# A change to a kernel

A Trainium2 kernel in raw Bass. Each change is traced through the code before it is run; then its result is given, and at the end why.

## The inputs

From the reference program:

~~~python
kernel_name = 'mk_pixart_seq_d1_seqx_r8_99ff40'
~~~

The reference program's inputs, by name, type and shape:

~~~text
x: float32 [8, 256, 128]
cond_1024: float32 [8, 128]
ctx_768: float32 [8, 1601, 96]
L0_xcond_ln1_w: float32 [128]
L0_xcond_ln1_b: float32 [128]
L0_xcond_g1_w: float32 [128, 128]
L0_xcond_g1_b: float32 [128]
L0_xcond_b1_w: float32 [128, 128]
L0_xcond_b1_b: float32 [128]
L0_xcond_ln2_w: float32 [128]
L0_xcond_ln2_b: float32 [128]
L0_xcond_g2_w: float32 [128, 128]
L0_xcond_g2_b: float32 [128]
L0_xcond_b2_w: float32 [128, 128]
L0_xcond_b2_b: float32 [128]
L0_xcond_sa_wq: float32 [128, 1024]
L0_xcond_sa_wkv: float32 [128, 2048]
L0_xcond_sa_wo: float32 [1024, 128]
L0_xcond_sa_bo: float32 [128]
L0_xcond_ca_lnc_w: float32 [96]
L0_xcond_ca_lnc_b: float32 [96]
L0_xcond_ca_wq: float32 [128, 1024]
L0_xcond_ca_wkv: float32 [96, 2048]
L0_xcond_ca_wo: float32 [1024, 128]
L0_xcond_ca_bo: float32 [128]
L0_xcond_ff_w1: float32 [128, 512]
L0_xcond_ff_b1: float32 [512]
L0_xcond_ff_w2: float32 [512, 128]
L0_xcond_ff_b2: float32 [128]
~~~

## The kernel

This version passes the check below. Parts that the changes do not touch are left out, as marked.

~~~python
from contextlib import ExitStack
import concourse.bass as bass
import numpy as np
from concourse import mybir
F32 = mybir.dt.float32
F32R = mybir.dt.float32r
ALU = mybir.AluOpType
ACT = mybir.ActivationFunctionType
AX = mybir.AxisListType
D = 128
DH = 64
PAIR = 2 * DH
N = 256
W = 2 * N
EPS = 1e-5
SCALE = DH ** -0.5
UNROLL = 4
# ... lines 18 to 24 stand in the diff
        self.lead = max(by for order in orders for _, _, by in order)
        self.lag = -min(by for order in orders for _, _, by in order)
        self.xuses = [w for w in self.pe if w[0] in xuses]
    @staticmethod
    def word(text):
        what, by = text.split("+") if "+" in text else (text, "0")
        name = what.rstrip("0123456789")
# ... lines 32 to 38 stand in the diff
        cuts = list(range(0, keys, chunk))
        self.chunks = [(a, b - a) for a, b in zip(cuts, cuts[1:] + [keys])]
        self.vgroups = [list(range(a, min(a + 4, len(self.tiles)))) for a in range(0, len(self.tiles), 4)]
        self.width = keys + keys % 2
    def unit_of(self, key):
        return (key - 1) // (2 * self.tile)
    def chunk_of(self, c):
        last = self.tiles[self.units[c][-1]]
        return max(k for k, (a, _) in enumerate(self.chunks) if a < sum(last))
def block_kernel(nc, xT_in, cT_in, ctx_in, cols_in, cols96_in, ada_in, packs, w1_in, w2_in,
# ... lines 49 to 52 left out
    DC = cols96_in.shape[0]
# ... lines 54 to 60 left out
    LNC = 512
    NLN = T // LNC
# ... lines 63 to 82 stand in the diff
        def sb(name, shape, dt=F32):
            return ctx.enter_context(nc.sbuf_tensor(name, shape, dt))
        def sem(name):
            return ctx.enter_context(nc.semaphore(name))
        xT = sb("xT", [D, T])
        ainT = sb("ainT", [D, T])
        ctxT_all = sb("ctxT_all", [D, CTX])
        cols = sb("cols", [D, cols_in.shape[1]])
        cols96 = sb("cols96", [DC, 2])
        condT = sb("condT", [D, B])
        mod = sb("mod", [D, 4, B])
        epsc = sb("epsc", [D, 1])
        warm = sb("warm", [D, 3])
        meanw = sb("meanw", [D, D])
        onesw = sb("onesw", [D, DH])
        ident = sb("ident", [D, D])
        rope = sb("rope", [PAIR, 2 * M])
        ropeq = sb("ropeq", [PAIR, 2 * N])
        kv_w = [sb(f"kv_w{i}", [D, 2 * PAIR]) for i in range(UNROLL)]
        q_w = [sb(f"q_w{i}", [D, PAIR]) for i in range(UNROLL)]
        o_w = [sb(f"o_w{i}", [PAIR, D]) for i in range(PAIRS)]
        select = sb("select", [D, GROUP, D])
        turned, swapped = ([sb(f"{name}{i}", [PAIR, W]) for i in range(SLOTS)]
                           for name in ("turned", "swapped"))
        QK = [sb(f"QK{i}", [PAIR, W]) for i in range(2)]
        qrotb = [sb(f"qrot{i}", [PAIR, N]) for i in range(2)]
        KH, KL = ([sb(f"{name}{i}", [PAIR, CROSS.width], F32R) for i in range(2)] for name in ("KH", "KL"))
        QH, QL = ([sb(f"{name}{i}", [PAIR, N], F32R) for i in range(UNROLL)] for name in ("QH", "QL"))
        MX = [sb(f"MX{i}", [PAIR, N], F32R) for i in range(2)]
        qturned, qswapped = ([sb(f"{name}{i}", [PAIR, N]) for i in range(2)] for name in ("qturned", "qswapped"))
        share = sb("share", [PAIR, D], F32R)
# ... lines 114 to 122 stand in the diff
        oTs = [sb(f"oTs{i}", [PAIR, N]) for i in range(PAIRS)]
        csq = [rope[:, i * CW:(i + 1) * CW].rearrange("p (t c) -> p t c", c=DC) for i in range(2)]
        ctree = sb("ctree", [D, 2 * CT, DC // 2])
        cmean, cstd = sb("cmean", [D, B * CT]), sb("cstd", [D, B * CT])
        S = [ctx.enter_context(nc.psum_tensor(f"S{i}", [D, 2, W], F32)) for i in range(2)]
        PB = [ctx.enter_context(nc.psum_tensor(f"PB{i}", [D, 512], F32)) for i in range(3)]
        OB = ctx.enter_context(nc.psum_tensor("OB", [D, 512], F32))
        SP, MP, KB, XB = S[0], S[1], PB[0:2], PB[2]
# ... lines 131 to 135 left out
        ff_out = [MP[:, 0, :], MP[:, 1, :], SP[:, 0, :], MP[:, 0, :]]
# ... lines 137 to 143 left out
        s_rows = sem("stack_rows_set")
# ... lines 145 to 153 left out
        class LayerNorm:
            def __init__(self, name, i, chunks, mean, var, spread, xc, sq, sd, rstd):
                self.i, self.chunks, self.split = i, chunks, len(chunks) == 1
                self.mean_bank, self.var_bank, self.spread_bank = mean, var, spread
                self.xc, self.sq = xc, sq
                self.rows, width = (2 * 32, N) if self.split else (32 * len(chunks), LNC)
                self.sd, self.rstd = sd[0:self.rows, 0:width], rstd[0:self.rows, 0:width]
                self.mean = sem(name + "_mean")
                self.centred = sem(name + "_centred")
                self.squared = sem(name + "_squared")
                self.var = sem(name + "_var")
                self.std = sem(name + "_std")
                self.inv = sem(name + "_inverse")
                self.cast = sem(name + "_broadcast")
                self.unit = sem(name + "_unit")
                self.done = sem(name + "_done")
            def x(self, k):
                return xT[:, self.chunks[k] * LNC:(self.chunks[k] + 1) * LNC]
        class ContextNorm:
            def __init__(self):
                self.load = [sem(f"ctx_loaded{b}") for b in range(B)]
                self.tree = sem("ctx_tree")
                self.mean = sem("ctx_mean")
                self.centred = sem("ctx_centred")
                self.squared = sem("ctx_squared")
                self.std = sem("ctx_std")
                self.inv = sem("ctx_inverse")
                self.unit = sem("ctx_unit")
                self.turned = sem("ctx_transposed")
                self.done = sem("ctx_done")
        class SelfSteps:
            def __init__(self, a):
                n = a.name
                self.w = [sem(f"{n}_weights_loaded{i}") for i in range(UNROLL)]
                self.wo = sem(n + "_wo_loaded")
                self.qk = sem(n + "_projected")
                self.t = sem(n + "_turned")
                self.c = sem(n + "_cosines")
                self.swap = [sem(f"{n}_swapped{i}") for i in range(SLOTS)]
                self.r = sem(n + "_rotated")
                self.h = sem(n + "_high")
                self.l = sem(n + "_low")
                self.v = sem(n + "_v_projected")
# ... lines 197 to 204 stand in the diff
                self.oe = sem(n + "_o_read")
                self.f = sem(n + "_fold")
                self.sum = sem(n + "_sum")
                self.inv = sem(n + "_sum_inverse")
                self.ot = sem(n + "_o_scaled")
                self.y = sem(n + "_y")
                self.added = sem(n + "_added")
        class CrossSteps:
            def __init__(self, a):
                n = a.name
                self.w = [sem(f"{n}_weights_loaded{i}") for i in range(UNROLL)]
                self.wo = [sem(f"{n}_wo_loaded{i}") for i in range(UNROLL)]
                self.qp = sem(n + "_q_projected")
                self.qt = sem(n + "_q_turned")
                self.qc = sem(n + "_q_cosines")
                self.qswap = [sem(f"{n}_q_swapped{i}") for i in range(2)]
                self.qa = sem(n + "_q_rotated")
                self.qh = sem(n + "_q_high")
                self.ql = sem(n + "_q_low")
                self.kp = sem(n + "_k_projected")
                self.kt = sem(n + "_k_turned")
                self.kc = sem(n + "_k_cosines")
                self.kswap = [sem(f"{n}_k_swapped{i}") for i in range(SLOTS)]
                self.ka = sem(n + "_k_rotated")
                self.kh = sem(n + "_k_high")
                self.kl = sem(n + "_k_low")
                self.vp = sem(n + "_v_projected")
                self.ve = sem(n + "_v_read")
# ... lines 233 to 240 stand in the diff
                self.acc = sem(n + "_acc")
                self.fold = sem(n + "_fold")
                self.oe = sem(n + "_o_read")
                self.sum = sem(n + "_sum")
                self.inv = sem(n + "_sum_inverse")
                self.ot = sem(n + "_o_scaled")
                self.y = sem(n + "_y")
                self.added = sem(n + "_added")
        all_chunks = list(range(NLN))
        p_halves = [PR[0][:, 0], PR[0][:, 1], PR[1][:, 0], PR[1][:, 1]]
        LN1 = LayerNorm("ln1", 0, all_chunks, [SP[:, 0], SP[:, 1], MP[:, 0], MP[:, 1]], XB, [SP[:, 0], SP[:, 1]], p_halves,
# ... lines 252 to 263 left out
        def run_steps(a, body, last=True):
            for j in range(-a.lead, STEPS + (a.lag if last else 0)):
                body(j)
        def times(J, n):
            return J * n
        def batch(J):
            return J // PAIRS
        def wait(eng, semaphore, value):
            if value > 0:
                eng.wait_ge(semaphore, value)
        def half(h):
            return slice(h * DH, (h + 1) * DH)
        a_ = CROSS
        NU, NK, NV = len(a_.units), len(a_.chunks), len(a_.vgroups)
        NM = 2 * NK - 1
        def in_order(order, do, ahead=()):
            def body(j):
                for what, k, by in order:
                    if 0 <= j + by < STEPS and (what, k, j + by) not in ahead:
                        do[what](j + by, k)
            return body
        def k_free(eng, J, c):
            wait(eng, x.s, times(J, NU) - 2 * NU + a_.unit_of(sum(a_.chunks[c])) + 1)
# ... lines 287 to 289 left out
        def q_free(eng, J):
            wait(eng, x.s, times(J, NU) - (UNROLL - 1) * NU)
        def P_of(J, c):
            return PR[(J * NU + c) % 4]
# ... lines 294 to 300 left out
            return Vb[J % 2][:, J % UNROLL // 2 * 2:J % UNROLL // 2 * 2 + 2, :]
        def added_up(J):
# ... lines 303 to 308 stand in the diff
            return a_.tiles[a_.units[c][0]][1], len(a_.units[c]) * N
        def q_bank(J):
            return MP[:, 0, 0:N] if J == 0 else XB[:, 0:N]
# ... lines 312 to 315 left out
        def last_step(words):
            def run(J, k):
                if J == STEPS - 1:
                    run_words(words[1][k], *words[0])
# ... lines 320 to 328 left out
                    run_words(what + str(k), *tables)
        def ahead(*orders):
# ... lines 331 to 336 stand in the diff
        RAMP_POOL = {63: "qa0"}, {63: "ql0"}
        def in_ramp(table, do):
            def run(J, _):
                if J in table:
                    run_ramp(table[J], do)
            return run
        def tokens(b):
            return ctxT_all[:, TOK + b * CW:TOK + (b + 1) * CW].rearrange("p (t c) -> p t c", c=DC)
        def over(stat, lo, hi):
            return stat[:, lo:hi].rearrange("p (t a) -> p t a", a=1).broadcast_to([D, hi - lo, DC])
# ... lines 347 to 359 left out
        def _(sp):
            for c in range(NLN):
                sp.dma_start(xT[:, c * LNC:(c + 1) * LNC], xT_in[:, c * LNC:(c + 1) * LNC]).then_inc(s_x[c], 16)
            for dst, source in ((condT, cT_in), (ada, ada_in), (cols, cols_in), (ropeq, rope_in[:, 2 * M:]),
                                (ident, ident_in)):
                sp.dma_start(dst[:], source).then_inc(s_const, 16)
            def self_weights(J, _):
                r = J % UNROLL
                kv, wq, _ = packs["sa"]
                wait(sp, z.v, J - UNROLL + 1)
                sp.dma_start(kv_w[r][:, :], kv[J % PAIRS]).then_inc(z.w[r], 16)
                sp.dma_start(q_w[r][:, :], wq[J % PAIRS]).then_inc(z.w[r], 16)
                for b in ((0, 1), (2, 3), (4,), (5,), (6,), (7,))[J] if J < 6 else ():
                    sp.dma_start(ctxT_all[:, TOK + b * CW:TOK + (b + 1) * CW], ctx_in[:, b * CW:(b + 1) * CW]
                                 ).then_inc(cx.load[b], 16)
            def self_swap(J, _):
                i = J % SLOTS
                wait(sp, z.t, J + 1)
                for k in range(2):
                    sp.dma_start(swapped[i][k::2, :], turned[i][1 - k::2, :]).then_inc(z.swap[i], 16)
                if J == B:
                    sp.dma_start(cols96[:], cols96_in).then_inc(s_cols, 16)
                if J == 2:
                    for pair in range(PAIRS):
                        sp.dma_start(o_w[pair][:, :], packs["sa"][2][pair]).then_inc(z.wo, 16)
                if ROPE <= J < ROPE + 4:
# ... lines 386 to 392 stand in the diff
                wait(sp, x.vp, times(J, NV) - (UNROLL - 1) * NV)
                if J < UNROLL:
                    wait(sp, z.v, STEPS - UNROLL + J + 1)
                sp.dma_start(kv_w[r][0:DC, :], kv[pair]).then_inc(x.w[r], 16)
                sp.dma_start(q_w[r][:, :], wq[pair]).then_inc(x.w[r], 16)
            def cross_out_weights(J, pair):
                r = J % UNROLL
                wait(sp, x.y, times(J, 1) - UNROLL + 1)
                if J < UNROLL:
                    wait(sp, z.y, B)
                sp.dma_start(o_w[r][:, :], packs["ca"][2][pair]).then_inc(x.wo[r], 16)
            def swap_q(J, _):
                i = J % 2
                wait(sp, x.qt, times(J, 1) + 1)
                for k in range(2):
                    sp.dma_start(qswapped[i][k::2, :], qturned[i][1 - k::2, :]).then_inc(x.qswap[i], 16)
            def swap_k(J, c):
                w = a_.chunks[c][1]
                wait(sp, x.kt, times(J, NK) + c + 1)
                if J == 0:
# ... lines 413 to 426 stand in the diff
            for c in range(NLN):
                sp.wait_ge(s_y, c + 1)
                sp.dma_start(outT[:, c * LNC:(c + 1) * LNC], xT[:, c * LNC:(c + 1) * LNC]
                             ).then_inc(s_out, 16)
            sp.wait_ge(s_out, 16 * NLN)
        @block.gpsimd
        def _(pool):
# ... lines 434 to 438 left out
            for k in range(GROUP):
                pool.memset(select[32 * k:32 * k + 1, k], 1.0).then_inc(s_sel, 1)
# ... lines 441 to 447 stand in the diff
                    "p (t a) -> p t a", a=1)
                if piece < 2:
                    b = 2 * g + piece
                    wait(pool, cx.tree, at)
                    if what == "sum":
# ... lines 453 to 457 left out
                    half = DC // 2
                    pool.tensor_tensor(ctree[:, piece * CT:(piece + 1) * CT, :], source[:, :, 0:half],
                                       source[:, :, half:DC], ALU.add).then_inc(cx.tree, 1)
# ... lines 461 to 500 left out
            def self_attention(do):
# ... lines 502 to 519 left out
                def fold(J, _):
                    P = PR[J % 4]
                    wait(pool, z.e, J + 1)
                    wait(pool, z.sum, J - 1)
# ... lines 524 to 526 left out
            def cross_words():
# ... lines 528 to 533 left out
                def low_q(J, _):
                    r = J % UNROLL
                    wait(pool, x.qh, times(J, 1) + 1)
# ... lines 537 to 539 left out
                def accumulate(J, c):
                    rows, w = rows_of(c)
                    acc = psum_acc[0:rows, :, 0:w]
                    wait(pool, x.e, times(J, NU) + c + 1)
                    if c == 1:
                        wait(pool, x.sum, times(J, 1))
                        pool.tensor_tensor(acc, P_of(J, 0)[0:rows], P_of(J, 1)[0:rows], ALU.add
                                           ).then_inc(x.acc, 2)
                    else:
                        if c < NU - 1:
                            wait(pool, x.acc, times(J, NU) + c)
                        else:
                            wait(pool, x.fold, times(J, 1) + 1)
                        pool.tensor_tensor(acc, acc, P_of(J, c)[0:rows, :, 0:w], ALU.add).then_inc(x.acc, 1)
                def fold(J, _):
                    wait(pool, x.acc, times(J, NU) + NU - 1)
                    rows = a_.tile
                    pool.tensor_tensor(psum_acc[0:rows, :, 0:N], psum_acc[0:rows, :, 0:N],
                                       psum_acc[0:rows, :, N:2 * N], ALU.add).then_inc(x.fold, 1)
# ... lines 559 to 566 left out
        def _(act):
            def copy(out, in_):
                return act.activation(out, in_, ACT.Copy)
            def norm(ln, by=""):
# ... lines 571 to 574 left out
                def root(_):
                    wait(act, ln.var, len(ln.chunks))
                    act.activation(ln.sd, ln.var_bank[0:ln.rows, 0:N if ln.split else LNC], ACT.Sqrt,
                                   bias=epsc[0:ln.rows, :]).then_inc(ln.std, 1)
# ... lines 579 to 587 left out
            def self_attention(do):
                def high_parts(J, _):
                    wait(act, z.r, J + 1)
                    wait(act, z.s, J - UNROLL + 1)
                    copy(high(J, 0, 0, W), QK[J % 2][:, :]).then_inc(z.h, 1)
                def read_v(J, _):
# ... lines 594 to 603 stand in the diff
                    wait(act, z.f, J - 3)
                    act.activation(PR[J % 4][:, :, :], SP[:, :, :], ACT.Exp, scale=SCALE).then_inc(z.e, 1)
                def read_o(J, _):
                    wait(act, z.pv, J + 1)
                    wait(act, z.ot, J - 1)
                    copy(oraws[J % 2][:, :], OB[:, 0:N]).then_inc(z.oe, 1)
                def context_squares(J, _):
                    in_ramp(RAMP_ACT, do)(J, 0)
# ... lines 612 to 630 left out
                def context_out(J, _):
                    if J in TURNS:
# ... lines 633 to 635 left out
                            act.wait_ge(s_cols, 16)
                        wait(act, cx.turned, TURNS[J] + 1)
# ... lines 638 to 644 stand in the diff
                def high_q(J, _):
                    wait(act, x.qa, times(J, 1) + 1)
                    q_free(act, J)
                    copy(QH[J % UNROLL][:, :], qrotb[J % 2][:, :]).then_inc(x.qh, 1)
                def high_k(J, c):
                    lo, w = a_.chunks[c]
# ... lines 651 to 653 left out
                    copy(KH[J % 2][:, lo:lo + w], KB[c % 2][:, 0:w]).then_inc(x.kh, 1)
                def read_v(J, g):
                    ts = a_.vgroups[g]
                    w = a_.tiles[ts[0]][1]
                    wait(act, x.vp, times(J, NV) + g + 1)
# ... lines 659 to 668 stand in the diff
                    wait(act, x.pv, times(J, NU) + c - 3)
                    wait(act, x.acc, times(J, NU) + c - 3)
                    act.activation(P_of(J, c)[0:rows, :, 0:w], SP[0:rows, :, 0:w], ACT.Exp, scale=SCALE
                                   ).then_inc(x.e, 1)
                def read_o(J, _):
# ... lines 674 to 686 stand in the diff
                def gelu(n):
                    f = n % FF
# ... lines 689 to 694 left out
                run_words("e3 out0 e4 out1 e5 out2 e6 g0 g1 oe0 g2 g3 g4 g5 g6 g7 bsquare0 g8 broot0 g9 g10 g11 bout0 "
# ... lines 696 to 698 left out
            act.wait_ge(s_set, 3)
            act.activation(warm[:, 0:1], epsc[:, :], ACT.Sqrt)
# ... lines 701 to 707 stand in the diff
        def _(dve):
            def adaln_vectors():
# ... lines 710 to 742 left out
            def self_attention(do):
                def turn(J, _):
                    i = J % SLOTS
                    wait(dve, z.qk, J + 1)
# ... lines 747 to 754 left out
                def rotate(J, _):
                    i = J % SLOTS
                    wait(dve, z.c, J + 1)
                    wait(dve, z.swap[i], J // SLOTS * 32 + 32)
                    wait(dve, z.l, J - 1)
# ... lines 760 to 767 stand in the diff
                    dve.reciprocal(XB[:, 0:N], XB[:, 0:N]).then_inc(z.inv, 1)
                def divide(J, _):
                    wait(dve, z.inv, J + 1)
                    wait(dve, z.oe, J + 1)
                    wait(dve, z.y, batch(J))
                    dve.tensor_tensor(oTs[J % PAIRS][:, :], oraws[J % 2][:, :], XB[:, 0:N], ALU.mult
                                      ).then_inc(z.ot, 1)
                def add(J, _):
                    if J % PAIRS == PAIRS - 1:
                        wait(dve, z.y, batch(J) + 1)
                        x_b = xT[:, batch(J) * N:batch(J) * N + N]
                        add_to_x(x_b, XB[:, 0:N], 8).then_inc(z.added, 1)
# ... lines 780 to 792 left out
                words = {"n": in_ramp(RAMP_DVE, do), "cn": context_inverse, "t": turn, "c": cosines, "r": rotate, "am": maximum,
# ... lines 794 to 796 left out
            def cross_words():
# ... lines 798 to 829 left out
                def low_k(J, c):
                    lo, w = a_.chunks[c]
                    wait(dve, x.kh, times(J, NK) + c + 1)
# ... lines 833 to 836 left out
                def reduce_max(J, u):
                    c, t = u // 2, u % 2
                    wait(dve, x.mp, times(J, NM) + u + 1)
                    if u == 0:
                        wait(dve, x.nm, times(J, 1))
                    w = a_.chunks[c][1]
                    if u == NM - 1:
                        dve.tensor_reduce(mxc[:, :, :, c].rearrange("p t h -> p h t"),
                                          MP[:, :, :].rearrange("p h (t n) -> p h t n", n=N)[:, :, :, 0:w], AX.X,
                                          ALU.max).then_inc(x.am, 1)
                    else:
# ... lines 848 to 855 stand in the diff
                    dve.reciprocal(XB[:, 0:N], XB[:, 0:N]).then_inc(x.inv, 1)
                def divide(J, _):
                    wait(dve, x.inv, times(J, 1) + 1)
                    wait(dve, x.oe, times(J, 1) + 1)
                    wait(dve, x.y, times(J, 1))
                    dve.tensor_tensor(oT[:, :], oraw[:, :], XB[:, 0:N], ALU.mult).then_inc(x.ot, 1)
                def add(J, _):
# ... lines 863 to 865 left out
                    add_to_x(x_b, XB[:, 0:N], 9 if J % PAIRS == 0 else None).then_inc(x.added, 1)
                do = {"qt": turn_q, "qc": cosines_q, "kt": turn_k, "kc": cosines_k, "ka": rotate_k, "kl": low_k,
                      "am": reduce_max, "nm": maximum, "rc": invert, "dv": divide, "ad": add}
                return do
            def cross(do, words):
                do["n"] = last_step(([norm(LN3)], ["centre0", "centre1 centre2", ""]))
                ramp = ("am0 zrc zdv am1 kl1 am2 centre0 ka2 centre1 kt3 kc3 kl2 am3 zad centre2 ka3 am4 kl3 am5 am6 nm "
# ... lines 873 to 885 left out
            words = self_attention(do)
            cross(do, words)
        @block.tensor
        def _(pe):
            def norm(ln, by=""):
# ... lines 891 to 901 left out
                def spread(k):
# ... lines 903 to 905 left out
                    for h in range(2) if ln.split else (k,):
                        part = bank[:, h * N:(h + 1) * N] if ln.split else bank[:, :]
# ... lines 908 to 914 stand in the diff
                uses = [w for w in first if w[0] in names and w[0::2] != ("q", 0)]
                for j in range(-a.lead, STEPS + a.lag):
                    uses += [(w, k, j + by) for w, k, by in a.xuses
                             if 0 <= j + by < STEPS and (w, k, j + by) not in first]
                return uses
            def x_free(uses, readers, J, word):
                for what, k, K in reversed(uses[:uses.index((*word, J))]):
                    semaphore, value = readers[what]
                    value = value(K, k)
                    if value is not None:
# ... lines 925 to 932 stand in the diff
                def project(J, _):
                    bank, x_b = KB[J % 2], ainT[:, batch(J) * N:batch(J) * N + N]
# ... lines 935 to 937 left out
                    wait(pe, z.ve, J - 1)
                    for part, weights in enumerate((q_w[J % UNROLL], kv_w[J % UNROLL])):
                        for h in range(2):
                            ins = pe.matmul(bank[half(h), part * N:(part + 1) * N], weights[:, half(h)], x_b,
                                            start=True, stop=True)
                    ins.then_inc(z.qk, 1)
                def project_v(J, _):
                    loaded(J)
                    wait(pe, z.r, J + 1)
                    for t in range(2):
                        at = batch(J) * N + t * D
                        for h in range(2):
                            ins = pe.matmul(KB[J % 2][half(h), t * PAIR:(t + 1) * PAIR],
                                            ainT[:, at + h * DH:at + (h + 1) * DH],
                                            kv_w[J % UNROLL][:, PAIR:2 * PAIR], start=True, stop=True)
                    ins.then_inc(z.v, 1)
                def max_scores(J, _):
                    wait(pe, z.h, J + 1)
                    wait(pe, z.am, J)
                    for t in range(2):
                        for h in range(2):
# ... lines 959 to 976 stand in the diff
                        terms = ((high(J, 1, lo, hi), high(J, 0, 0, N)), (low(J, 1, lo, hi), high(J, 0, 0, N)),
                                 (high(J, 1, lo, hi), low(J, 0, 0, N)), (share[:, :], MX[J % 2][:, :]))
                        for n, (keys, queries) in enumerate(terms):
                            for h in range(2):
                                ins = pe.matmul(SP[:, h, t * N:(t + 1) * N], keys[half(h)], queries[half(h)],
                                                start=(n == 0), stop=(n == len(terms) - 1))
                    ins.then_inc(z.s, 1)
                def transposes(J, _):
                    if J in TURNS:
                        b, g = TURNS[J] // CG, TURNS[J] % CG
                        wait(pe, cx.unit, 2 * b + 2)
                        wait(pe, z.oe, J)
# ... lines 989 to 993 left out
                    if J in FIRST:
                        wait(pe, z.oe, J)
                        wait(pe, z.added, 2)
                        first[FIRST[J]](0)
                def products(J, _):
                    wait(pe, z.oe, J)
# ... lines 1000 to 1002 left out
                    wait(pe, z.ve, J + 1)
# ... lines 1004 to 1009 left out
                def sums(J, _):
                    wait(pe, z.f, J + 1)
                    x_free(uses, readers, J, ("sum", 0))
                    for h in range(2):
                        ins = pe.matmul(XB[half(h), 0:N], onesw[:, :], added_up(J)[:, h, :], start=True, stop=True)
                    ins.then_inc(z.sum, 1)
                def output(J, _):
                    if J % PAIRS == PAIRS - 1:
                        wait(pe, z.wo, 16 * PAIRS)
                        wait(pe, z.ot, J + 1)
                        x_free(uses, readers, J, ("o", 0))
                        for p in range(PAIRS):
                            for h in range(2):
                                ins = pe.matmul(XB[half(h), 0:N], o_w[p][:, half(h)], oTs[p][:, :],
# ... lines 1024 to 1037 stand in the diff
                def project_q(J, _):
                    loaded(J)
                    if J == 0:
                        pe.wait_ge(LNF.done, 1)
                        wait(pe, z.am, STEPS)
                    else:
                        if J % (2 * PAIRS) == 0:
                            pe.wait_ge(LN2.done, J // (2 * PAIRS))
                        x_free(uses, readers, J, ("q", 0))
                    for h in range(2):
                        ins = pe.matmul(q_bank(J)[half(h), :], q_w[J % UNROLL][:, half(h)],
                                        ainT[:, batch(J) * N:batch(J) * N + N], start=True, stop=True)
                    ins.then_inc(x.qp, 1)
                def project_k(J, c):
# ... lines 1052 to 1055 left out
                    if J == 0 and c < 2:
                        wait(pe, z.ve, STEPS - 1 + c)
# ... lines 1058 to 1064 left out
                def project_v(J, g):
# ... lines 1066 to 1076 left out
                def max_scores(J, u):
                    (lo, w), last = a_.chunks[u // 2], u == NM - 1
                    w += w % 2
                    wait(pe, x.kh, times(J, NK) + u // 2 + 1)
                    wait(pe, x.am, times(J, NM) + u)
                    if u == 0:
                        wait(pe, x.qh, times(J, 1) + 1)
# ... lines 1084 to 1087 left out
                    for t in range(2) if last else (u % 2,):
                        for h in range(2):
                            at = t * N if last else 0
# ... lines 1091 to 1111 stand in the diff
                    for k, t in enumerate(a_.units[c]):
                        lo, w = a_.tiles[t]
                        terms = ((KH[i][:, lo:lo + w], QH[r]), (KL[i][:, lo:lo + w], QH[r]),
                                 (KH[i][:, lo:lo + w], QL[r]), (share[:, 0:w], MX[i]))
                        for n, (keys, queries) in enumerate(terms):
                            for h in range(2):
                                ins = pe.matmul(SP[0:w, h, k * N:(k + 1) * N], keys[half(h)], queries[half(h), :],
                                                start=(n == 0), stop=(n == len(terms) - 1))
                    ins.then_inc(x.s, 1)
                def products(J, c):
                    if c == 0:
                        wait(pe, x.oe, times(J, 1))
                        if J == 0:
                            wait(pe, LN2.std, 1)
                    wait(pe, x.ve, times(J, NV) + a_.units[c][-1] // 4 + 1)
                    wait(pe, x.e, times(J, NU) + c + 1)
# ... lines 1128 to 1134 left out
                def sums(J, _):
                    wait(pe, x.acc, times(J, NU) + NU)
                    x_free(uses, readers, J, ("sum", 0))
                    for h in range(2):
                        ins = pe.matmul(XB[half(h), 0:N], onesw[0:a_.tile, :], psum_acc[0:a_.tile, h, 0:N],
                                        start=True, stop=True)
                    ins.then_inc(x.sum, 1)
                def output(J, _):
                    r = J % UNROLL
                    wait(pe, x.wo[r], J // UNROLL * 16 + 16)
                    wait(pe, x.ot, times(J, 1) + 1)
                    x_free(uses, readers, J, ("o", 0))
                    for h in range(2):
# ... lines 1148 to 1154 stand in the diff
                def ramp_mean(k):
                    pe.wait_ge(z.e, STEPS)
# ... lines 1157 to 1159 left out
                def ramp_variance(k):
                    pe.wait_ge(z.oe, STEPS)
                    others["var"](k)
                def ramp_spread(k):
                    pe.wait_ge(x.am, NM)
                    others["spread"](k)
                run_ramp(RAMP, do, last_self(words), {"mean": ramp_mean, "var": ramp_variance, "spread": ramp_spread})
# ... lines 1167 to 1170 left out
                def variance(k):
                    pe.wait_ge(x.am, NM * STEPS)
# ... lines 1173 to 1176 left out
                def hidden(n):
# ... lines 1178 to 1185 left out
                    if n == 2:
                        pe.wait_ge(x.e, NU * STEPS)
# ... lines 1188 to 1198 left out
                def last_mean(_):
                    pe.wait_ge(x.oe, STEPS)
# ... lines 1201 to 1216 left out
                                stop=True)
            ins.then_inc(s_ada_mm, 1)
# ... lines 1219 to 1225 stand in the diff
    import concourse.bacc as bacc
    from concourse.bass_utils import run_bass_kernel_spmd
# ... lines 1228 to 1238 left out
    inv = np.float32(1) / (10000.0 ** (np.arange(0, DH, 2) / DH)).astype(np.float32)
# ... lines 1240 to 1273 left out
~~~

## The check

Each version is built for the chip and then run in the instruction-level simulator with its race detector on. The run must end, and the outputs must be finite and agree with the reference within bounds. A version can fail by a data race, a semaphore race, a deadlock, NaN or inf, wrong values, a read of memory that it has not written, or a refusal by the build. The simulator fills memory that was never written with NaN and refuses most reads of bytes that still belong to an earlier tile.

## Change 1, to the kernel above

~~~diff
--- before.py
+++ after.py
@@ -18,7 +18,7 @@
 GROUP = 4
 SLOTS = 4
 class Stage:
-    def __init__(self, name, pe, dve, act, pool, sp, xuses=("m", "sum", "o")):
+    def __init__(self, name, pe, dve, act, pool, sp, xuses=("sum", "o")):
         self.name = name
         orders = [[self.word(w) for w in text.split()] for text in (pe, dve, act, pool, sp)]
         self.pe, self.dve, self.act, self.pool, self.sp = orders
@@ -32,7 +32,7 @@
         return name, int("0" + what[len(name):]), int(by)
 class Cross(Stage):
     def __init__(self, name, rows, keys, tile, chunk, pe, dve, act, pool, sp):
-        super().__init__(name, pe, dve, act, pool, sp, ("q", "v", "m", "sum", "o"))
+        super().__init__(name, pe, dve, act, pool, sp, ("q", "v", "sum", "o"))
         self.rows, self.keys, self.tile = rows, keys, tile
         self.tiles = [(a, min(tile, keys - a)) for a in range(0, keys, tile)]
         self.units = [list(range(a, min(a + 2, len(self.tiles)))) for a in range(0, len(self.tiles), 2)]
@@ -63,20 +63,20 @@
     CTX = B * M + 56
     TOK = CTX - B * CW
     SELF = Stage("sa",
-                 "qk+3 v+2 sum+-1 p+-1 s a+2 ct m+1 o+-1 n",
+                 "qk+3 v+2 sum+-1 p+-1 s a+2 ct o+-1 n",
                  "r+2 am+1 t+3 rc+-1 dv+-1 c+3 ad+-1 cn n",
-                 "e mr+1 ca cn ve+3 h+3 oe",
+                 "e ca cn ve+3 h+3 oe",
                  "l+2 cp f cq",
-                 "w+3 x+2")
+                 "w+3 x+2 n+1 mx+1")
     CROSS = Cross("ca", DC, M, 124, 512,
-                  "a3 k0+1 v3+-1 p1+-1 a4 s3+-1 q+1 p2+-1 a5 s4+-1 v0 n0 k1+1 s5+-1 a6 v1 n1 k2+1 p3+-1 m n2 "
+                  "a3 k0+1 v3+-1 p1+-1 a4 s3+-1 q+1 p2+-1 a5 s4+-1 v0 n0 k1+1 s5+-1 a6 v1 n1 k2+1 p3+-1 n2 "
                   "a0+1 s6+-1 p4+-1 v2 n3 a1+1 s0 sum+-1 p5+-1 p6+-1 n4 s1 a2+1 k3+1 p0 o+-1 n5 s2",
                   "ka0+1 am5 kt1+1 kl0+1 kc1+1 am6 nm n0 kt2+1 ka1+1 kc2+1 am0+1 n1 ka2+1 kl1+1 am1+1 rc+-1 "
                   "dv+-1 n2 am2+1 kt3+1 kl2+1 ad+-1 kc3+1 am3+1 ka3+1 kt0+2 am4+1 kc0+2 qt+2 qc+2 kl3+1",
-                  "e3+-1 e4+-1 ve0 kh0+1 e5+-1 ve1 qh+1 mr n0 kh1+1 e6+-1 ve2 n1 e0 oe+-1 kh2+1 e1 n2 e2 "
+                  "e3+-1 e4+-1 ve0 kh0+1 e5+-1 ve1 qh+1 n0 kh1+1 e6+-1 ve2 n1 e0 oe+-1 kh2+1 e1 n2 e2 "
                   "kh3+1 ve3",
                   "c2+-1 c3+-1 qa+1 c4+-1 c5+-1 cf+-1 c6+-1 c1 ql+1",
-                  "w+2 k3 k0+1 q+1 k1+1 wo k2+1")
+                  "w+2 k3 k0+1 q+1 k1+1 mx wo k2+1")
     assert B == PAIRS == 2 * UNROLL and LNC == 2 * N and T == GROUP * LNC
     assert all(B * M - b * (M - CW) >= 0 and (M - CW) * b + (512 - 4 * DC) * 3 <= TOK for b in range(B))
     with ExitStack() as ctx:
@@ -114,9 +114,9 @@
         Vb = [sb(f"V{i}", [D, len(CROSS.tiles), PAIR]) for i in range(2)]
         PR = [sb(f"P{i}", [D, 2, W]) for i in range(4)]
         psum_acc = sb("psum_acc", [D, 2, W])
-        nmx = sb("nmx", [D, 2, 2])
+        nmx = [sb(f"nmx{i}", [D, 2, 2], F32R) for i in range(2)]
         mxc = sb("mxc", [D, 2, 2, len(CROSS.chunks)])
-        nmxc = sb("nmxc", [D, 2, 2])
+        nmxc = [sb(f"nmxc{i}", [D, 2, 2], F32R) for i in range(2)]
         oraw = sb("oraw", [PAIR, N])
         oT = sb("oT", [PAIR, N])
         oraws = [sb(f"oraws{i}", [PAIR, N]) for i in range(2)]
@@ -197,8 +197,7 @@
                 self.ve = sem(n + "_v_read")
                 self.a = sem(n + "_max_scores")
                 self.am = sem(n + "_max")
-                self.mt = sem(n + "_max_rows")
-                self.mr = sem(n + "_max_rows_copied")
+                self.mr = [sem(f"{n}_max_rows{i}") for i in range(2)]
                 self.s = sem(n + "_scores")
                 self.e = sem(n + "_exp")
                 self.pv = sem(n + "_pv")
@@ -233,8 +232,7 @@
                 self.mp = sem(n + "_max_scores")
                 self.am = sem(n + "_max_reduced")
                 self.nm = sem(n + "_max")
-                self.mt = sem(n + "_max_rows")
-                self.mr = sem(n + "_max_rows_copied")
+                self.mr = [sem(f"{n}_max_rows{i}") for i in range(2)]
                 self.s = sem(n + "_scores")
                 self.e = sem(n + "_exp")
                 self.pv = sem(n + "_pv")
@@ -303,6 +301,11 @@
             return psum_acc[:, :, J % 2 * N:J % 2 * N + N]
         def both(table):
             return table.rearrange("p (a n) -> p a n", a=1).broadcast_to([PAIR, 2, N])
+        def max_to_rows(sp, negated, rows, semaphore):
+            for h in range(2):
+                for t in range(2):
+                    sp.dma_start(rows[h * DH:h * DH + 1, t * D:t * D + D].bitcast(F32), negated[:, h, t:t + 1].bitcast(F32)
+                                 ).then_inc(semaphore, 16)
         def halves(tile):
             return tile.rearrange("p (a n) -> p a n", n=N)
         def rows_of(c):
@@ -331,6 +334,7 @@
             return [(what, k, J) for order in orders for what, k, J in map(Stage.word, order.split())]
         def last_self(do):
             return {"z" + w: (lambda k, w=w: do[w](STEPS - 1, k)) for w in do}
+        RAMP_SP = {62: "w", 63: "w+1 k0"}
         RAMP_PE = {61: "k0", 62: "k1 q0", 63: "k2"}
         RAMP_DVE = {61: "kt0 kc0", 62: "ka0 kt1 kc1 qt0 qc0 kl0", 63: "ka1 kt2 kc2"}
         RAMP_ACT = {62: "kh0", 63: "qh0 kh1"}
@@ -386,7 +390,10 @@
                     lo, hi = ((J - ROPE + i) * M // 2 for i in range(2))
                     sp.wait_ge(cx.tree, tree_end("var", B // 2 - 1, 2))
                     sp.dma_start(rope[:, lo:hi], rope_in[:, lo:hi]).then_inc(s_rope, 16)
-            run_steps(SELF, in_order(SELF.sp, {"w": self_weights, "x": self_swap}))
+            def self_max(J, _):
+                wait(sp, z.am, J + 1)
+                wait(sp, z.s, J - 1)
+                max_to_rows(sp, nmx[J % 2], MX[J % 2], z.mr[J % 2])
             def cross_weights(J, pair):
                 r = J % UNROLL
                 kv, wq, _ = packs["ca"]
@@ -413,14 +420,21 @@
                     wait(sp, z.r, STEPS - SLOTS + c + 1)
                 for k in range(2):
                     sp.dma_start(swapped[c][k::2, 0:w], turned[c][1 - k::2, 0:w]).then_inc(x.kswap[c], 16)
+            def cross_max(J, _):
+                wait(sp, x.nm, J + 1)
+                wait(sp, x.s, times(J, NU) - NU)
+                max_to_rows(sp, nmxc[J % 2], MX[J % 2], x.mr[J % 2])
             def cross_weights_of(J, _):
                 cross_weights(J, J % PAIRS)
             def cross_out_weights_of(J, _):
                 cross_out_weights(J, J % PAIRS)
-            do = {"q": swap_q, "k": swap_k, "w": cross_weights_of, "wo": cross_out_weights_of}
-            ramp = "w w+1 k0 k1 q k2"
+            do = {"q": swap_q, "k": swap_k, "mx": cross_max, "w": cross_weights_of,
+                  "wo": cross_out_weights_of}
+            run_steps(SELF, in_order(SELF.sp, {"w": self_weights, "x": self_swap, "mx": self_max,
+                                               "n": in_ramp(RAMP_SP, do)}))
+            ramp = "k1 q k2 k3 mx"
             run_ramp(ramp, do)
-            run_steps(a_, in_order(a_.sp, do, ahead(ramp)))
+            run_steps(a_, in_order(a_.sp, do, ahead(*RAMP_SP.values(), ramp)))
             sp.wait_ge(x.ka, NK * STEPS)
             sp.dma_start(w1_sb[:, :], w1_in).then_inc(s_w1, 16)
             sp.dma_start(w2_sb[:, :], w2_in).then_inc(s_w1, 16)
@@ -441,7 +455,9 @@
                 pool.wait_ge(s_sel, k + 2)
             for i in range(2):
                 pool.memset(KH[i][:, CROSS.keys:CROSS.width].bitcast(F32), 0.0).then_inc(s_rows, 1)
-            pool.memset(share[:, :].bitcast(F32), 1.0 / DH).then_inc(s_rows, 1)
+            pool.memset(share[:, :].bitcast(F32), 1.0).then_inc(s_rows, 1)
+            for i in range(2):
+                pool.memset(MX[i][:, :].bitcast(F32), 0.0).then_inc(s_rows, 1)
             def tree(what, g, piece):
                 at = tree_end(what, g, 0)
                 out = (cmean if what == "sum" else cstd)[:, 2 * g * CT:2 * (g + 1) * CT].rearrange(
@@ -594,10 +610,6 @@
                     wait(act, z.v, J + 1)
                     wait(act, z.pv, J - UNROLL + 1)
                     copy(VS(J), KB[J % 2][:, 0:N].rearrange("p (t n) -> p t n", n=PAIR)).then_inc(z.ve, 1)
-                def rows_of_max(J, _):
-                    wait(act, z.mt, J + 1)
-                    wait(act, z.s, J - 1)
-                    copy(MX[J % 2][:, :], XB[:, 0:N]).then_inc(z.mr, 1)
                 def exponentials(J, _):
                     wait(act, z.s, J + 1)
                     wait(act, z.pv, J - 3)
@@ -638,7 +650,7 @@
                         act.activation(ctxT_all[0:DC, at:at + w], OB[0:DC, 0:w], ACT.Identity,
                                        scale=cols96[:, 0:1], bias=cols96[:, 1:2]).then_inc(cx.done, 1)
                 first = norm(LNF)
-                words = {"cn": context_squares, "ca": context_out, "h": high_parts, "ve": read_v, "mr": rows_of_max,
+                words = {"cn": context_squares, "ca": context_out, "h": high_parts, "ve": read_v,
                                                     "e": exponentials, "oe": read_o}
                 run_steps(SELF, in_order(SELF.act, words))
             def cross_words():
@@ -659,10 +671,6 @@
                     wait(act, x.pv, times(J, NU) - 2 * NU + min((ts[-1]) // 2, NU - 1) + 1)
                     copy(Vb[J % 2][0:w, ts[0]:ts[-1] + 1, :],
                          XB[0:w, 0:len(ts) * PAIR].rearrange("p (t n) -> p t n", n=PAIR)).then_inc(x.ve, 1)
-                def rows_of_max(J, _):
-                    wait(act, x.mt, times(J, 1) + 1)
-                    wait(act, x.s, times(J, NU) - NU)
-                    copy(MX[J % 2][:, :], XB[:, 0:N]).then_inc(x.mr, 1)
                 def exponentials(J, c):
                     rows, w = rows_of(c)
                     wait(act, x.s, times(J, NU) + c + 1)
@@ -674,13 +682,13 @@
                     wait(act, x.pv, times(J, NU) + NU)
                     wait(act, x.ot, times(J, 1))
                     copy(oraw[:, :], OB[:, 0:N]).then_inc(x.oe, 1)
-                do = {"qh": high_q, "kh": high_k, "ve": read_v, "mr": rows_of_max, "e": exponentials, "oe": read_o}
+                do = {"qh": high_q, "kh": high_k, "ve": read_v, "e": exponentials, "oe": read_o}
                 return do
             def cross(do):
                 do["n"] = last_step(([norm(LN3)], ["square0 square1", "square2", "root0"]))
                 def table(k):
                     act.activation(warm[:, 1 + k:2 + k], epsc[:, :], (ACT.Sqrt, ACT.Exp)[k])
-                ramp = ("table0 square0 kh2 square1 kh3 ve0 square2 ve1 root0 mr table1 e0 ve2 e1 kh0+1 out0 qh+1 e2 "
+                ramp = ("table0 square0 kh2 square1 kh3 ve0 square2 ve1 root0 table1 e0 ve2 e1 kh0+1 out0 qh+1 e2 "
                         "out1 ve3 kh1+1 out2")
                 run_ramp(ramp, do, norm(LN2), {"table": table})
                 run_steps(a_, in_order(a_.act, do, ahead(*RAMP_ACT.values(), ramp)), False)
@@ -701,7 +709,7 @@
             run_words("square0 square1 square2 square3 root", norm(LN1))
             act.wait_ge(s_mod, 8)
             run_words("out0 out1 out2 out3", norm(LN1))
-            act.wait_ge(s_rows, 3)
+            act.wait_ge(s_rows, 5)
             self_attention(do)
             cross(do)
         @block.vector
@@ -760,8 +768,8 @@
                     dve.tensor_tensor(QK[J % 2][:, :], KB[J % 2][:, :], swapped[i][:, :], ALU.add).then_inc(z.r, 1)
                 def maximum(J, _):
                     wait(dve, z.a, J + 1)
-                    wait(dve, z.mt, J)
-                    dve.tensor_reduce(nmx[:, :, :], MP[:, :, :].rearrange("p h (t n) -> p h t n", n=N), AX.X, ALU.max,
+                    wait(dve, z.mr[J % 2], J // 2 * 64)
+                    dve.tensor_reduce(nmx[J % 2][:, :, :], MP[:, :, :].rearrange("p h (t n) -> p h t n", n=N), AX.X, ALU.max,
                                       negate=True).then_inc(z.am, 1)
                 def invert(J, _):
                     wait(dve, z.sum, J + 1)
@@ -848,8 +856,9 @@
                         dve.tensor_reduce(mxc[:, t, :, c:c + 1], MP[:, :, 0:w], AX.X, ALU.max).then_inc(x.am, 1)
                 def maximum(J, _):
                     wait(dve, x.am, times(J, NM) + NM)
-                    wait(dve, x.mt, times(J, 1))
-                    dve.tensor_reduce(nmxc[:, :, :], mxc[:, :, :, :], AX.X, ALU.max, negate=True
+                    wait(dve, x.mr[J % 2], J // 2 * 64)
+                    dve.tensor_reduce(nmxc[J % 2][:, :, :], mxc[:, :, :, :].rearrange("p t h c -> p h t c"), AX.X,
+                                      ALU.max, negate=True
                                       ).then_inc(x.nm, 1)
                 def invert(J, _):
                     wait(dve, x.sum, times(J, 1) + 1)
@@ -908,7 +917,7 @@
                         ins = pe.matmul(part, select[0:ln.rows, h, :], ln.rstd, start=True, stop=True)
                     ins.then_inc(ln.cast, 1)
                 return {by + "mean": mean, by + "var": variance, by + "spread": spread}
-            RAMP = ("a0 zsum0 zp0 a1 mean0 mean1 k3 a2 zo0 a3 var0 a4 var1 mean2 v0 a5 v1 var2 a6 m k0+1 s0 v2 q+1 s1 k1+1 "
+            RAMP = ("a0 zsum0 zp0 a1 mean0 mean1 k3 a2 zo0 a3 var0 a4 var1 mean2 v0 a5 v1 var2 a6 k0+1 s0 v2 q+1 s1 k1+1 "
                     "p0 spread0 spread1 k2+1 s2 p1 spread2 v3 a0+1 a1+1 a2+1 k3+1")
             def x_uses(a, first=()):
                 names = [w[0] for w in a.xuses]
@@ -925,8 +934,7 @@
                         return wait(pe, semaphore, value)
             def self_attention(do):
                 uses = x_uses(SELF)
-                readers = {"m": (z.mr, lambda K, k: K + 1),
-                           "sum": (z.ot, lambda K, k: K + 1),
+                readers = {"sum": (z.ot, lambda K, k: K + 1),
                            "o": (z.added, lambda K, k: batch(K) + 1 if K % PAIRS == PAIRS - 1 else None)}
                 def loaded(J):
                     wait(pe, z.w[J % UNROLL], J // UNROLL * 32 + 32)
@@ -959,18 +967,9 @@
                             ins = pe.matmul(MP[:, h, t * N:(t + 1) * N], high(J, 0, t * D, t * D + D)[half(h)],
                                             high(J, 1, 0, N)[half(h)], start=True, stop=True)
                     ins.then_inc(z.a, 1)
-                def max_rows(J, _):
-                    wait(pe, z.am, J + 1)
-                    x_free(uses, readers, J, ("m", 0))
-                    for t in range(2):
-                        for h in range(2):
-                            ins = pe.matmul(XB[half(h), t * D:(t + 1) * D],
-                                            nmx[:, h, t:t + 1].broadcast_to([D, DH]), ident[:, :],
-                                            start=True, stop=True)
-                    ins.then_inc(z.mt, 1)
                 def scores(J, _):
                     wait(pe, z.l, J + 1)
-                    wait(pe, z.mr, J + 1)
+                    wait(pe, z.mr[J % 2], J // 2 * 64 + 64)
                     wait(pe, z.e, J)
                     for t in range(2):
                         lo, hi = t * D, t * D + D
@@ -1024,14 +1023,14 @@
                                                 start=(p == 0), stop=(p == PAIRS - 1))
                         ins.then_inc(z.y, 1)
                 first = norm(LNF)
-                words = {"qk": project, "v": project_v, "a": max_scores, "m": max_rows, "s": scores, "p": products,
+                words = {"qk": project, "v": project_v, "a": max_scores, "s": scores, "p": products,
                          "sum": sums, "o": output, "ct": transposes, "n": in_ramp(RAMP_PE, do)}
                 run_steps(SELF, in_order(SELF.pe, words), False)
                 return words
             def cross_words():
                 uses = x_uses(a_, ahead(*RAMP_PE.values(), RAMP))
                 readers = {"q": (x.qc, lambda K, k: K + 1), "v": (x.ve, lambda K, k: K * NV + k + 1),
-                           "m": (x.mr, lambda K, k: K + 1), "sum": (x.ot, lambda K, k: K + 1),
+                           "sum": (x.ot, lambda K, k: K + 1),
                            "o": (x.added, lambda K, k: K + 1)}
                 def loaded(J):
                     wait(pe, x.w[J % UNROLL], J // UNROLL * 32 + 32)
@@ -1091,21 +1090,12 @@
                             ins = pe.matmul(MP[:, h, at:at + w], QH[J % UNROLL][half(h), t * D:(t + 1) * D],
                                             KH[J % 2][half(h), lo:lo + w], start=True, stop=True)
                     ins.then_inc(x.mp, 1)
-                def max_rows(J, _):
-                    wait(pe, x.nm, times(J, 1) + 1)
-                    x_free(uses, readers, J, ("m", 0))
-                    for t in range(2):
-                        for h in range(2):
-                            ins = pe.matmul(XB[half(h), t * D:(t + 1) * D],
-                                            nmxc[:, t, h:h + 1].broadcast_to([D, DH]), ident[:, :],
-                                            start=True, stop=True)
-                    ins.then_inc(x.mt, 1)
                 def scores(J, c):
                     r, i = J % UNROLL, J % 2
                     wait(pe, x.kl, times(J, NK) + a_.chunk_of(c) + 1)
                     if c == 0:
                         wait(pe, x.ql, times(J, 1) + 1)
-                        wait(pe, x.mr, times(J, 1) + 1)
+                        wait(pe, x.mr[J % 2], J // 2 * 64 + 64)
                         if J == 0:
                             wait(pe, LN2.centred, NLN - 1)
                     wait(pe, x.e, times(J, NU) + c)
@@ -1148,7 +1138,7 @@
                         ins = pe.matmul(XB[half(h), 0:N], o_w[r][:, half(h)], oT[:, :], start=True, stop=True)
                     ins.then_inc(x.y, 1)
                 do = {"q": project_q, "k": project_k, "v": project_v, "a": max_scores,
-                      "m": max_rows, "s": scores, "p": products, "sum": sums, "o": output}
+                      "s": scores, "p": products, "sum": sums, "o": output}
                 return do
             def cross(do, words):
                 others = norm(LN2)
@@ -1219,7 +1209,7 @@
             run_words("var0 var1 var2 var3", first)
             pe.wait_ge(s_sel, 1 + GROUP)
             run_words("spread0 spread1 spread2 spread3", first)
-            pe.wait_ge(s_rows, 3)
+            pe.wait_ge(s_rows, 5)
             words = self_attention(do)
             cross(do, words)
 def kernel(**inputs):
~~~

### Trace

1. Hunks in order.
- `xuses` loses "m" in both stages. The order strings drop PE `m` and ACT `mr`, and SP gains `mx` plus a self `n+1`.
- `nmx` and `nmxc` become pairs of F32R tiles.
- `mt` and `mr` become a list `mr` of two semaphores in each class.
- New `max_to_rows` issues four SBUF-to-SBUF DMAs into MX rows 0 and 64.
- `RAMP_SP` moves cross `w`, `w+1`, `k0` into self steps. New `self_max` and `cross_max`; the SP ramp becomes "k1 q k2 k3 mx".
- `share` goes from 1/DH to 1.0, MX gets a memset, and `s_rows` waits go from 3 to 5.
- ACT `rows_of_max` and PE `max_rows` are removed, along with their readers and RAMP word.
- The DVE `maximum` functions change output tile and wait; the scores waits become `mr[J % 2]`.

2. Arithmetic. The last score term is `(share[:, :], MX[J % 2][:, :])` per half. Formerly 64 equal rows times 1/64 gave the negated maximum. Now one row per half carries it, 63 rows are zero and the weight is 1.0, so the sum is again the negated maximum. The rows written are `h * DH`, 0 and 64, which are the first rows of the two halves. The 63 zero rows come from `pool.memset(MX[i][:, :].bitcast(F32), 0.0)`; nothing printed writes them afterwards.

3. Index order. Self reduces MP `p h (t n)`, giving [p, h, t]. Cross reduces mxc [D, t, h, c] through "p t h c -> p h t c", also giving [p, h, t]. `negated[:, h, t:t + 1]` fits both, and partition p goes to column t*128+p, which is the query number in both max_scores layouts (`t * D` slices). Values agree.

4. Operand legality. The source is [128, 1] and the destination [1, 128]: 128 elements each, partitions taken from dim 0, 512 contiguous bytes at the destination. Both are bitcast to F32, so no cast is asked of SP, which the Trainium skill's DMA page reserves for the GpSimd queue. Whether the builder wants equal shapes rather than equal counts is not shown and remains a risk. `tensor_reduce` writing F32R keeps a 4-byte output, and max is not an additive accumulation. The F32 bitcast writes to F32R tiles follow a form already used on `share` and `KH`.

5. First write of MX. Could the DMA of J=0 precede the memset? `self_max` waits `z.am >= 1`, which needs `z.a`, issued by PE after `pe.wait_ge(s_rows, 5)`. The increments are KH 2, share 1, MX 2, total 5. Closed.

6. Reuse of MX in self. DMA J waits `z.s >= J - 1`. For J=2 that is 1, so scores 0 are complete; for J=63 it is 62, so scores 61, the last user of MX[1], are complete.
   At the change of stage, `cross_max(0)` rewrites MX[0], last read by scores 62. Its wait on `x.nm` follows the cross `a0..a6`, queued on PE after self scores 63, and scores 63 waits `z.e >= 63`, that is exp 62, which waited for scores 62. `cross_max(1)` has x.s wait NU-NU=0, but MX[1] was read by self scores 63, and PE waits `z.e >= STEPS` in `ramp_mean`, ahead of cross `a6` on which nm depends. For J=2 the wait is NU: all scores of step 0.

7. Reuse of nmx and nmxc. DVE waits `mr[J % 2] >= J // 2 * 64`: J=2 gives 64, J=63 gives 1984, exactly the earlier DMAs of that parity. Both tiles are released properly.

8. Semaphore counts. Each step adds 4*16=64 to one list entry. Can J+2's increments help meet J's wait? DMA J+2 waits `z.s >= J + 1`, and scores J first waited for the full 64*(J//2+1). So two batches on one entry never overlap, and the skill's warning about two DMAs sharing a count does not bite: all four of a batch are awaited together. The cross pair repeats this with `x.s >= (J+1)*NU` for J+2.

9. SP in the self loop. Body J-1 issues w(J+2), x(J+1), n(J), mx(J). r(J+1) precedes am(J) on DVE, and x(J+1) precedes mx(J) on SP; t(J+2), needed by the next x, follows am(J). No cycle.
   The rope wait on `cx.tree` sits inside x(ROPE), at SP body ROPE-2, and now delays mx(ROPE-1). Formerly it already delayed x(ROPE+1), hence r(ROPE+1), stopping DVE at body ROPE-1, ACT at h(ROPE+1) in body ROPE-2, and Pool at l(ROPE+1) in body ROPE-1. Scores up to ROPE-2 have their mx already, so Pool still completes f(ROPE-2) and that body. The reach of each engine is no shorter.

10. End of self. SP body 61 does w(0) with `z.v >= 61`, then mx(62). PE k0 at body 61 needs that weight. SP body 62 does w(1), then k0, which waits for kt0 at DVE body 61, then mx(63), which needs am(63) of DVE body 62. ka0 follows in DVE body 62 and needs k0, issued ahead of mx(63). kt0 needs PE k0, after scores 61, whose mx was issued at SP body 60. The weight overwrite is covered because v(60) follows qk(60).

11. Cross ramp. mx(0) waits nm. Before nm DVE does ka2, kt3, ka3, which need k2 and k3, and both are ahead of mx in "k1 q k2 k3 mx". PE before a6 needs only earlier weights; w(2) comes later. `ahead(*RAMP_SP.values(), ramp)` holds w0, w1, k0 to k3, q and mx, so none is issued twice.

12. Cross steady body. Before nm(j) DVE needs the k0(j+1) swap, issued before mx. k1(j+1) waits kt1(j+1), which precedes nm. k2(j+1) stands after mx, and kt2 after nm. wo(j) is used by o(j) in PE body j+1. Nothing circular appears.

13. Removed XB use. With "m" gone, self `sum` waits on the previous `o` or, where that reader gives None, on z.ot of the previous sum. In cross, v2 now waits for x.ve of v1 directly. Each remaining XB writer follows its predecessor's reader. The LN2 and LN3 bank arguments are left out and no fault is drawn from them.

14. Forecast. No certain fault was found. The riskiest access is the DMA into MX[J % 2] while earlier scores may read it; `wait(sp, z.s, J - 1)`, with `wait(sp, x.s, times(J, NU) - NU)` in cross, closes it. Remaining doubt is a build refusal over the transposed DMA shapes. A pass is expected.

Verdict before the run: it passes the check (chance of passing: 77 in 100).

### Result

The version passed the check.

## Why change 1 passed

A near version deadlocked:

~~~text
DeadlockException: Deadlock detected!
simulate(): machine quiescent with 5 timeline(s) still parked — deadlock:
  Core 0: DVE waits for PE, PE waits for SP, SP waits for DVE.
  Core 0: DVE is stuck at I-10766 (EventSemaphore, just before kernel.py:823): ca_k_projected (Sem196) is 0 and must be >= 1. PE I-19452 (Matmult, kernel.py:1059) would add 1, but comes 2 instructions after I-19450, where PE is stuck; 255 more instructions would add to it.
[cut]
~~~

From that version to this one:

~~~diff
--- before.py
+++ after.py
@@ -68,5 +68,5 @@
                  "e ca cn ve+3 h+3 oe",
                  "l+2 cp f cq",
-                 "w+3 x+2 mx+1")
+                 "w+3 x+2 n+1 mx+1")
     CROSS = Cross("ca", DC, M, 124, 512,
                   "a3 k0+1 v3+-1 p1+-1 a4 s3+-1 q+1 p2+-1 a5 s4+-1 v0 n0 k1+1 s5+-1 a6 v1 n1 k2+1 p3+-1 n2 "
@@ -335,4 +335,5 @@
         def last_self(do):
             return {"z" + w: (lambda k, w=w: do[w](STEPS - 1, k)) for w in do}
+        RAMP_SP = {62: "w", 63: "w+1 k0"}
         RAMP_PE = {61: "k0", 62: "k1 q0", 63: "k2"}
         RAMP_DVE = {61: "kt0 kc0", 62: "ka0 kt1 kc1 qt0 qc0 kl0", 63: "ka1 kt2 kc2"}
@@ -394,5 +395,4 @@
                 wait(sp, z.s, J - 1)
                 max_to_rows(sp, nmx[J % 2], MX[J % 2], z.mr[J % 2])
-            run_steps(SELF, in_order(SELF.sp, {"w": self_weights, "x": self_swap, "mx": self_max}))
             def cross_weights(J, pair):
                 r = J % UNROLL
@@ -431,7 +431,9 @@
             do = {"q": swap_q, "k": swap_k, "mx": cross_max, "w": cross_weights_of,
                   "wo": cross_out_weights_of}
-            ramp = "w w+1 k0 k1 q k2 k3 mx"
+            run_steps(SELF, in_order(SELF.sp, {"w": self_weights, "x": self_swap, "mx": self_max,
+                                               "n": in_ramp(RAMP_SP, do)}))
+            ramp = "k1 q k2 k3 mx"
             run_ramp(ramp, do)
-            run_steps(a_, in_order(a_.sp, do, ahead(ramp)))
+            run_steps(a_, in_order(a_.sp, do, ahead(*RAMP_SP.values(), ramp)))
             sp.wait_ge(x.ka, NK * STEPS)
             sp.dma_start(w1_sb[:, :], w1_in).then_inc(s_w1, 16)
~~~

The easiest place to break was the handover from self to cross steps on SP. `self_max` adds `wait(sp, z.am, J + 1)` to SP's in-order stream, so SP now waits for DVE's maximum; before change 1 the self steps on SP had `wait(sp, z.t, J + 1)`, whose last turn t(63) stands in DVE body 60, but no wait on `z.am`.

DVE's `RAMP_DVE` entry 61 runs `kt0` in body 61, before am(63) in body 62. kt0 needs PE's `k0`, from `RAMP_PE` entry 61. k0 needs cross weight 0 from SP.

In the near version the self run ended before the ramp "w w+1 k0 …", so SP reached mx(63), needing `z.am` of 64, before issuing `w`. That closes the ring in the message: "DVE waits for PE, PE waits for SP, SP waits for DVE". `ca_k_projected` is 0 and must be >= 1, with PE stuck two instructions short of the matmul at I-19452. The SP instruction is cut; mx(63) is likely.

Here "w+3 x+2 n+1 mx+1" with `RAMP_SP = {62: "w", 63: "w+1 k0"}` issues w(0) in SP body 61, before mx(62) and mx(63). Its own wait is `z.v` of 61, met by v(60) in PE body 58. The rule comes from the code's queue orders and the message.

On a chip. No chip run of this version is shown, and a pass in the simulator leaves that open.

The trace in hindsight. The forecast was right. Step 10 decided it: "SP body 61 does w(0) with `z.v >= 61`, then mx(62)", with am(63) in DVE body 62 behind kt0 in body 61. One detail of step 9 is wrong: ACT would stop at ve(ROPE+1), which stands before h(ROPE+1) in body ROPE-2 and waits for v(ROPE+1), itself behind r(ROPE+1). The body is the same, so the step's conclusion stands. Recounted: `s_rows` totals 2+1+2=5; nmx reuse at J=63 waits 31*64=1984; the cross MX wait at J=2 is NU.

Step 10's "needs that weight" rests on left-out lines of `project_k`; the near run's "PE waits for SP" fits it. Step 13 set the left-out LN2 and LN3 bank arguments aside. The pass settles, for the build and simulator, step 4's doubt about unequal DMA shapes.

To carry over. When a DMA queue gains a wait on a compute engine, check that every load needed by that engine's earlier work, directly or through another engine, is issued ahead of the new wait, above all where one stage's steps overlap the next stage's ramp.
